# A change to a kernel

A Trainium2 kernel in raw Bass. Each change is traced through the code before it is run; then its result is given, and at the end why.

## The inputs

From the reference program:

~~~python
kernel_name = 'mk_seq_preln_d1_jaxref_r2_d8caa2'
_drawn_inputs = setup_inputs
def setup_inputs(seed: int=0):
    np.random.seed(seed)
    _w = jnp.asarray
    def _L0_attn_setup():
        import jax, jax.numpy as jnp
        import numpy as np
        EMBED_DIM = 512
        NUM_HEADS = 16
        HEAD_DIM = EMBED_DIM // NUM_HEADS
        FEATURE_EPS = 1e-06
        DEN_EPS = 1e-06
        key = jax.random.key(seed)
        k_x, k_qw, k_qb, k_ow, k_ob = jax.random.split(key, 5)
        b, l = (2, 1024)
        x = jax.random.normal(k_x, (b, l, EMBED_DIM), dtype=jnp.float32)
        s = 1.0 / np.sqrt(EMBED_DIM)
        qkv_w = jax.random.uniform(k_qw, (3 * EMBED_DIM, EMBED_DIM), minval=-s, maxval=s, dtype=jnp.float32)
        qkv_b = jax.random.uniform(k_qb, (3 * EMBED_DIM,), minval=-s, maxval=s, dtype=jnp.float32)
        out_w = jax.random.uniform(k_ow, (EMBED_DIM, EMBED_DIM), minval=-s, maxval=s, dtype=jnp.float32)
        out_b = jax.random.uniform(k_ob, (EMBED_DIM,), minval=-s, maxval=s, dtype=jnp.float32)
        return {'x': x, 'qkv_w': qkv_w, 'qkv_b': qkv_b, 'out_w': out_w, 'out_b': out_b}
    _L0_attn_in = _L0_attn_setup()
    def _L0_ffn_setup():
        import jax, jax.numpy as jnp
        import numpy as np
        EPS = 1e-05
        key = jax.random.key(seed)
        kx, kw, kb = jax.random.split(key, 3)
        B, S, K, N = (8, 4096, 512, 512)
        x = jax.random.normal(kx, (B, S, K), dtype=jnp.float32)
        W = jax.random.normal(kw, (N, K), dtype=jnp.float32) * 0.02
        weight_scale = jnp.maximum(jnp.max(jnp.abs(W), axis=1, keepdims=True) / 127.0, EPS)
        weight_int8 = jnp.clip(jnp.round(W / weight_scale), -128, 127).astype(jnp.int8)
        bias = jax.random.normal(kb, (N,), dtype=jnp.float32) * 0.01
        return {'x': x, 'weight_int8': weight_int8, 'weight_scale': weight_scale, 'bias': bias}
    _L0_ffn_in = _L0_ffn_setup()
    _d = {'L0_attn_x': _L0_attn_in['x'], 'L0_attn_qkv_w': _L0_attn_in['qkv_w'], 'L0_attn_qkv_b': _L0_attn_in['qkv_b'], 'L0_attn_out_w': _L0_attn_in['out_w'], 'L0_attn_out_b': _L0_attn_in['out_b'], 'L0_ffn_weight_int8': _L0_ffn_in['weight_int8'], 'L0_ffn_weight_scale': _L0_ffn_in['weight_scale'], 'L0_ffn_bias': _L0_ffn_in['bias']}
    _x0 = _d['L0_attn_x']
    _d['L0_attn_x'] = jax.random.normal(jax.random.fold_in(jax.random.key(seed), 1), (8, 1024, 512), dtype=_x0.dtype)
    del _x0
    return _d
def setup_inputs(seed=0):
    import zlib
    import numpy as np
    out = dict(_drawn_inputs(seed))
    spreads = {}
    factors = {'L0_attn_qkv_b': 3.677, 'L0_ffn_bias': 6.282}
    for name, (base, spread) in spreads.items():
        noise = np.random.default_rng([zlib.crc32(name.encode()), seed]).standard_normal(out[name].shape)
        drawn = base * np.exp(spread * noise) if base else spread * noise
        out[name] = jnp.asarray(drawn.astype(out[name].dtype))
    for name, factor in factors.items():
        out[name] = (out[name] * factor).astype(out[name].dtype)
    return out
~~~

## The kernel

This version passes the check below. Parts that the changes do not touch are left out, as marked.

~~~python
from contextlib import ExitStack
import numpy as np
import concourse.bass as bass
from concourse import mybir
ALU = mybir.AluOpType
ACT = mybir.ActivationFunctionType
AX = mybir.AxisListType
F32 = mybir.dt.float32
F32R = mybir.dt.float32r
BF16 = mybir.dt.bfloat16
F16 = mybir.dt.float16
I8 = mybir.dt.int8
I32 = mybir.dt.int32
I16 = mybir.dt.int16
P = 128
# ... lines 16 to 21 left out
SCALE_FLOOR = 1e-20
EXPONENT_BITS = 0x7F800000
def build(nc, x, qkv_wt, qkv_b, qk_b, out_wt, out_b, ffn_wt, ffn_scale, ffn_bias, out):
    B, L, E = x.shape
    HEADS = 16
    D = E // HEADS
    EC = E // P
    CHUNK = P
    CB = L // CHUNK
    GROUP = 2
    GT = GROUP * CHUNK
    N = B * CB
    HG = HEADS // 4
    QK = 2 * HG
    PAIRS = QK // 2
    VW = D + 1
    HB = HEADS // 2
    APART = HB - 1
# ... lines 40 to 53 left out
    BIAS_PARTS = (0, P // 2, 3 * P // 4)
# ... lines 55 to 64 left out
    SCORE_FACTOR = SCORE_TOP / (D * QK_TOP ** 2)
# ... lines 66 to 68 left out
    with ExitStack() as top:
        def sem(name):
            return top.enter_context(nc.semaphore(name))
        def buf(stack, name, shape, dt=F32):
            return stack.enter_context(nc.sbuf_tensor(name, shape, dt))
        ident = buf(top, "ident", [P, P])
        ident_bf = buf(top, "ident_bf", [P, P], BF16)
        ident_half = buf(top, "ident_half", [P, P], F16)
# ... lines 77 to 92 left out
        w_hi = buf(top, "w_hi", [P, EC, 3 * E], F16)
        w_lo = buf(top, "w_lo", [P, EC, 3 * E], F16)
# ... lines 95 to 142 left out
        sums_ready = sem("sums_ready")
        sums_read = sem("sums_read")
        bounds_ready = sem("bounds_ready")
        power_step = sem("power_step")
        ident_half_ready = sem("ident_half_ready")
        kt_ready = sem("kt_ready")
        kn_done = sem("kn_done")
        o_ready = sem("o_ready")
        den_ready = sem("den_ready")
        rden_ready = sem("rden_ready")
        attn_ready = sem("attn_ready")
        low_copied = sem("low_copied")
        num_ready = sem("num_ready")
# ... lines 156 to 163 stand in the diff
        at_hi_done = sem("at_hi_done")
        at_lo_done = sem("at_lo_done")
        op_ready = sem("op_ready")
        x1_ready = sem("x1_ready")
        stats2_ready = sem("stats2_ready")
        x1_read = sem("x1_read")
        moments_step = sem("moments_step")
        var_ready = sem("var_ready")
        roots_ready = sem("roots_ready")
        inverses_ready = sem("inverses_ready")
        refined = sem("refined")
        refine_step = sem("refine_step")
        last_scaled = sem("last_scaled")
# ... lines 177 to 190 left out
        def upto(c, per=1, k=None):
            return c * per + (per if k is None else k)
        def updates_state(c):
            return 0 <= c < N and c % CB < CB - 1
        def updates(c):
            return c - c // CB
        block = top.enter_context(nc.Block())
        with ExitStack() as one:
            wo_hi = buf(one, "wo_hi", [P, EC, E], F16)
            wo_lo = buf(one, "wo_lo", [P, EC, E], F16)
# ... lines 201 to 214 left out
            xt_hi = buf(one, "xt_hi", [P, 2, EC, GT], F16)
            xt_lo = buf(one, "xt_lo", [P, 2, EC, GT], F16)
            relu = buf(one, "relu", [P, 4, GT])
            f_t = buf(one, "f_t", [P, QK, GT])
            v1 = buf(one, "v1", [P, 2, GROUP, HEADS, VW])
            v_halves = buf(one, "v_halves", [P, 2, GROUP, HEADS, 2, VW], F16)
            v_hi, v_lo = v_halves[:, :, :, :, 0, :], v_halves[:, :, :, :, 1, :]
            halves_of = x1_ring[:, RING // 2:RING, :].rearrange("p t n -> p (t n)").bitcast(F16).rearrange(
                "p (a b r g t) -> p a b r g t", a=2, b=2, r=4, g=HG)
            am_hi, am_lo = halves_of[:, 0], halves_of[:, 1]
            qk_hi = buf(one, "qk_hi", [P, 2, QK, GT], F16)
            qk_lo = buf(one, "qk_lo", [P, 2, QK, GT], F16)
            stack = buf(one, "stack", [P, 2, 2, HEADS, GT], F16)
            slab = stack[:, :, :, :, :].rearrange("p b a h t -> p (b a h t)")
            stage = [slab.bitcast(F32)[:, at * EC * E:(at + 1) * EC * E].rearrange("p (c n) -> p c n", c=EC) for at in (2, 1, 3)]
# ... lines 230 to 243 left out
            qk_scale = buf(one, "qk_scale", [P, 2])
            w_scale = buf(one, "w_scale", [P, 3])
            wo_bound = buf(one, "wo_bound", [P, 1])
            wo_power = buf(one, "wo_power", [P, 1])
            wo_inverse = buf(one, "wo_inverse", [P, 1])
            wo_scale = buf(one, "wo_scale", [P, 1])
            out_unscale = buf(one, "out_unscale", [P, 1])
            eps_scaled = buf(one, "eps_scaled", [P, 2])
            a_scale = buf(one, "a_scale", [P, 1])
            v_scale = buf(one, "v_scale", [P, 1])
            den_eps = buf(one, "den_eps", [P, 1])
            v_bias_scaled = buf(one, "v_bias_scaled", [P, E])
# ... lines 256 to 265 stand in the diff
            num = buf(one, "num", [P, 2, APART, D])
            at_hi = buf(one, "at_hi", [P, EC, P], F16)
            at_lo = buf(one, "at_lo", [P, EC, P], F16)
            stats2 = buf(one, "stats2", [P, 2, 6])
            def bank(name, shape):
                return one.enter_context(nc.psum_tensor(name, shape, F32))
            unit = bank("unit", [P, 2, 512])
            sc = bank("sc", [P, 2, HG, CHUNK])
            o_st = bank("o_st", [P, 3, 512])
            o, st = o_st[:, 0:2, :], o_st[:, 2, :]
            o_flat = o_st[:, :, :].rearrange("p a n -> p (a n)")
            o_parts = [o_flat[:, a * 512:a * 512 + 2 * HB * VW].rearrange("p (s h w) -> p s h w", s=2, w=VW) for a in range(2)]
# ... lines 278 to 291 left out
            def _(sp):
# ... lines 293 to 321 left out
                def stack_part(g, kq, n, since=1):
# ... lines 323 to 325 left out
                    units = slice(kq * HG, (kq + 1) * HG)
# ... lines 327 to 330 left out
                    src = qk_hi if part == "hi" else qk_lo
                    for r in range(4):
                        sp.dma_start(stack[s * D:(s + 1) * D, g % 2, kq, r * HG:(r + 1) * HG, :],
                                     src[r * D:(r + 1) * D, g % 2, units, :]).then_inc(stacked[kq][g % 2], 16)
# ... lines 335 to 384 left out
                for t in range(RING):
                    if t == RING // 2:
                        sp.wait_ge(o_ready, upto(N - 1, 2))
# ... lines 388 to 391 left out
            def _(pool):
# ... lines 393 to 396 left out
                pool.affine_select(out=ident[:, :], in_=ident[:, :], compare_op=ALU.not_equal, fill=1.0,
                                   base=0, pattern=[[-1, P]], channel_multiplier=1).then_inc(pool_consts, 1)
                pool.memset(part_of[:, :], 0.0).then_inc(part_of_ready, 1)
                for n, at in enumerate(BIAS_PARTS):
                    pool.wait_ge(part_of_ready, n + 1)
                    pool.affine_select(out=part_of[:, :], in_=part_of[:, :], compare_op=ALU.not_equal, fill=1.0,
                                       base=-at, pattern=[[-1, 3]], channel_multiplier=1).then_inc(part_of_ready, 1)
                def add_bias(c, since=AHEAD):
# ... lines 405 to 409 left out
                    pool.tensor_tensor(xs[:, c % CB, :], xs[:, c % CB, :], o_bias[:, :], ALU.add).then_inc(xb_ready, 1)
                def refine_rstd(g, since=3):
# ... lines 412 to 419 left out
                    pool.tensor_scalar(t2[:, :], t1[:, :], -0.5 * X_TOP, 1.5 * X_TOP, ALU.mult, ALU.add).then_inc(ln_step, 1)
                    pool.wait_ge(ln_step, g * LN_STEPS + 4)
                    pool.tensor_tensor(rstd[:, :], r0[:, :], t2[:, :], ALU.mult).then_inc(ln_step, 1)
                def split_qk(g, p, since=1):
# ... lines 424 to 427 left out
                    pool.tensor_tensor(qk_lo[:, g % 2, own, :], f_t[:, own, :], qk_hi[:, g % 2, own, :], ALU.subtract
                                       ).then_inc(qk_lo_done, 1)
                def split_values(c, since=GROUP):
                    if not since <= c < N:
                        return
                    at = (slice(None), c // GROUP % 2, c % GROUP)
                    pool.wait_ge(v_hi_done, upto(c))
                    pool.tensor_tensor(v_lo[at], v1[at], v_hi[at], ALU.subtract).then_inc(v_lo_done, 1)
                def mask(c, r):
                    if not 0 <= c < N:
                        return
                    pool.wait_ge(sc_low, upto(c, 4, r + 1))
                    pool.nop(nofuse=True)
                    pool.affine_select(out=am_hi[:, c % 2, r, :, :], in_=am_hi[:, c % 2, r, :, :], compare_op=ALU.is_ge, fill=0.0,
                                       base=0, pattern=[[0, HG], [1, CHUNK]], channel_multiplier=-1)
                    pool.affine_select(out=am_lo[:, c % 2, r, :, :], in_=am_lo[:, c % 2, r, :, :], compare_op=ALU.is_ge, fill=0.0,
                                       base=0, pattern=[[0, HG], [1, CHUNK]], channel_multiplier=-1).then_inc(masked, 1)
# ... lines 445 to 471 stand in the diff
                refine_rstd(1, 0)
                split_qk(0, 1, 0)
                split_qk(0, 2, 0)
# ... lines 475 to 481 stand in the diff
                mask(0, 2)
                split_qk(1, 1)
                mask(0, 3)
                mask(1, 0)
                split_qk(1, 2)
                split_qk(1, 3)
                split_values(1, 0)
                mask_state(0)
                mask(1, 1)
                refine_rstd(3)
                split_state(0)
                mask(1, 2)
# ... lines 494 to 595 left out
                def refine(cols, turn):
# ... lines 597 to 601 left out
                    pool.tensor_scalar(root_and_terms[:, cols], root_and_terms[:, cols], -0.5, 1.5, ALU.mult, ALU.add).then_inc(refine_step, 1)
# ... lines 603 to 607 left out
            def _(pe):
# ... lines 609 to 624 left out
                def project_qk(g, i, since=1, dst=None):
                    if not since <= g < N // GROUP:
                        return
                    f = ((i + HG) % QK) * P
# ... lines 629 to 633 left out
                    for n, (k, wp, xp) in enumerate(terms):
                        if g == 0 and i % HG == 0 and n % (3 * HALF) == 0:
                            pe.wait_ge(w_lo_done, 2 * (i // HG) + k // HALF + 1)
# ... lines 637 to 652 left out
                def transpose_keys(c):
                    if not updates_state(c):
                        return
                    par, at = place(c)
                    dst = take_bank("kt", c % GROUP, kn_done, updates(c) + 1).bitcast(F16)
# ... lines 658 to 660 left out
                    for p, part in enumerate((qk_hi, qk_lo)):
                        for g in range(HG):
                            mm = pe.transpose(dst[:, (p * HG + g) * P:(p * HG + g + 1) * P], part[:, par, g, at], ident_half[:, :])
                    mm.then_inc(kt_ready, 1)
                def scores(c, r):
                    if not 0 <= c < N:
                        return
                    par, at = place(c)
                    if r == 0 and c % GROUP == 0:
                        pe.wait_ge(stacked[0][par], (c // (2 * GROUP) + 1) * STACK_DMAS * 16)
                        pe.wait_ge(stacked[1][par], (c // (2 * GROUP) + 1) * STACK_DMAS * 16)
                    if 4 * c + r >= 2:
                        pe.wait_ge(sc_low, 4 * c + r - 1)
                    for n in range(HG):
                        h = n * HG + r
                        mm = pe.matmul(sc[:, r % 2, n, :], stack[0:3 * D, par, 0, h, at], stack[0:3 * D, par, 1, h, at],
# ... lines 677 to 697 left out
                    pe.wait_ge(at_lo_done, upto(c))
                    terms = [(k, wp, xp) for k in range(EC) for wp, xp in ((wo_hi, at_hi), (wo_lo, at_hi), (wo_hi, at_lo))]
                    for n, (k, wp, xp) in enumerate(terms):
                        mm = pe.matmul(out_bank(c), xp[:, k, :], wp[:, k, :], start=(n == 0), stop=(n == len(terms) - 1))
                    mm.then_inc(op_ready, 1)
                def outputs(c, half):
                    if not 0 <= c < N:
                        return
                    par, at = place(c)
                    if half == 0:
                        if c > 0:
                            pe.wait_ge(attn_ready, upto(c - 1))
                        pe.wait_ge(v_lo_done, upto(c))
# ... lines 711 to 724 stand in the diff
                        dst = o[:, half, n * VW:(n + 1) * VW]
                        if n < APART:
                            pe.matmul(o_parts[half][:, :, n, :], high, v_halves[:, par, c % GROUP, h, :, :],
                                      start=clear, stop=False, skip_group_check=True)
                        else:
                            pe.matmul(dst, high, v_hi[:, par, c % GROUP, h, :], start=False, stop=False, skip_group_check=True)
                            pe.matmul(dst, high, v_lo[:, par, c % GROUP, h, :], start=False, stop=False, skip_group_check=True)
                        mm = pe.matmul(dst, low, v_hi[:, par, c % GROUP, h, :], start=False, stop=(n == HB - 1), skip_group_check=True)
                        clear = False
                    mm.then_inc(o_ready, 1)
                def keys_values(c):
                    if not updates_state(c):
                        return
                    par, _at = place(c)
                    pe.wait_ge(kn_done, updates(c) + 1)
                    pe.wait_ge(v_lo_done, upto(c))
                    if updates(c) > 0:
                        pe.wait_ge(s_added, updates(c))
                    for g in range(HG):
                        for a in range(4):
                            pe.matmul(st[a * D:(a + 1) * D, 2 * g * VW:2 * (g + 1) * VW].rearrange("p (s w) -> p s w", w=VW),
                                      kn[:, 0, g, a * D:(a + 1) * D], v_halves[:, par, c % GROUP, 4 * g + a, :, :],
                                      start=(g == 0), stop=False, skip_group_check=True)
                        for a in range(4):
                            mm = pe.matmul(st[a * D:(a + 1) * D, (2 * g + 1) * VW:2 * (g + 1) * VW], kn[:, 1, g, a * D:(a + 1) * D],
                                           v_hi[:, par, c % GROUP, 4 * g + a, :], start=False, stop=(g == HG - 1), skip_group_check=True)
                    mm.then_inc(st_ready, 1)
                pe.wait_ge(pool_consts, 4)
                def sum_squares(n):
                    dst = sum_banks[n]
                    for i in range(EC):
                        pe.wait_ge(squares_ready[n][i // HALF], 1)
                        pe.matmul(dst, ones_bf[:, :], squares[n][:, i, :], start=(i == 0), stop=False, skip_group_check=True)
                    pe.wait_ge(bias_squared, 1)
                    pe.matmul(dst, ones_bf[0:1, :], bias_squares[0:1, n * E:(n + 1) * E],
                              start=False, stop=True, skip_group_check=True).then_inc(sums_ready, 1)
# ... lines 761 to 973 left out
            def _(act):
# ... lines 975 to 981 left out
                def split_x(c, since=AHEAD, src=None):
# ... lines 983 to 990 left out
                    act.activation(xt_hi[:, c // GROUP % 2, :, c % GROUP * P:(c % GROUP + 1) * P],
                                   src.rearrange("p (c n) -> p c n", c=EC), ACT.Copy).then_inc(xt_hi_done, 1)
                def features(g, i, since=1, src=None):
                    if not since <= g < N // GROUP:
                        return
                    f = (i + HG) % QK
# ... lines 997 to 1002 left out
                def split_qk(g, p, since=1):
                    if not since <= g < N // GROUP:
                        return
                    at, own = slice(2 * p % 4, 2 * p % 4 + 2), slice(2 * p, 2 * p + 2)
# ... lines 1007 to 1009 left out
                    if g > 1 and p == 0:
                        act.wait_ge(kt_ready, updates(GROUP * g - 2))
                    if g > 1:
                        act.wait_ge(o_ready, upto(GROUP * g - 3, 2))
                    act.wait_ge(qk_done, g * QK + 2 * p + 2)
                    act.activation(f_t[:, own, :], relu[:, at, :], ACT.Identity, bias=eps_scaled[:, side:side + 1]).then_inc(qk_eps_done, 1)
                    act.activation(qk_hi[:, g % 2, own, :], relu[:, at, :], ACT.Identity, bias=eps_scaled[:, side:side + 1]
                                   ).then_inc(qk_hi_done, 1)
                def split_values(c, since=GROUP):
                    if not since <= c < N:
                        return
                    at = (slice(None), c // GROUP % 2, c % GROUP)
                    if c >= AHEAD:
                        act.wait_ge(o_ready, upto(c - AHEAD, 2))
                        act.wait_ge(st_ready, updates(c - AHEAD + 1))
                    act.wait_ge(v_done, upto(c))
                    act.activation(v_hi[at], v1[at], ACT.Copy).then_inc(v_hi_done, 1)
                def copy_scores(c, r):
                    if not 0 <= c < N:
                        return
                    if r == 0 and c >= 2:
                        act.wait_ge(o_ready, upto(c - 2, 2))
                    act.wait_ge(sc_ready, upto(c, 4, r + 1))
                    act.activation(am_hi[:, c % 2, r, :, :], sc[:, r % 2, :, :], ACT.Copy, scale=SCORE_FACTOR).then_inc(sc_copied, 1)
                def copy_keys(c):
                    if not updates_state(c):
                        return
                    if updates(c) > 0:
                        act.wait_ge(st_ready, updates(c))
                    act.wait_ge(kt_ready, updates(c) + 1)
                    act.activation(kn[:, :, :, :], unit[:, unit_bank[("kt", c % GROUP)], :].bitcast(F16).rearrange(
                        "p (a g n) -> p a g n", a=2, g=HG), ACT.Copy).then_inc(kn_done, 1)
                def split_state(c):
                    if not updates_state(c):
# ... lines 1044 to 1051 stand in the diff
                    if c > 0:
                        act.wait_ge(num_ready, upto(c - 1))
                    act.wait_ge(o_ready, upto(c, 2))
                    act.activation(num[:, :, :, :], o[:, :, HB * VW:(HB + APART) * VW].rearrange("p a (h w) -> p a h w", w=VW)[:, :, :, 0:D],
                                   ACT.Copy).then_inc(low_copied, 1)
                def early_roots():
                    act.wait_ge(var_ready, 1)
                    act.activation(root_and_terms[:, 0:EARLY], ve_all[:, 0:EARLY], ACT.Sqrt).then_inc(roots_ready, 1)
                def late_roots():
                    act.wait_ge(var_ready, 2)
                    act.activation(root_and_terms[:, EARLY:N], ve_all[:, EARLY:N], ACT.Sqrt).then_inc(roots_ready, 1)
                def split_attn(c):
                    if not 0 <= c < N:
                        return
                    act.wait_ge(at_ready, upto(c))
                    act.activation(at_hi[:, :, :], out_bank(c).rearrange("p (c n) -> p c n", c=EC), ACT.Copy).then_inc(at_hi_done, 1)
# ... lines 1068 to 1070 left out
                def high_out():
                    act.wait_ge(out_step, OUT_STEPS)
                    act.activation(wo_hi[:, :, :], wo_stage, ACT.Copy, scale=wo_scale[:, 0:1]).then_inc(wo_hi_done, 1)
# ... lines 1074 to 1080 left out
                def high_half(n, h):
                    own = slice(HALF * h, HALF * (h + 1))
                    act.wait_ge(power_step, SCALE_AT[WEIGHT_ORDER.index(n)])
                    act.activation(w_hi[:, own, n * E:(n + 1) * E], stage[n][:, own, :], ACT.Copy,
# ... lines 1085 to 1088 left out
                def copy_idents():
                    act.wait_ge(pool_consts, 4)
                    act.activation(ident_half[:, :], ident[:, :], ACT.Copy).then_inc(ident_half_ready, 1)
                    act.activation(ident_bf[:, :], ident[:, :], ACT.Copy).then_inc(ffn_w_ready, 1)
                def first_features(i):
                    act.wait_ge(power_step, FEATURES_AT[i // HG])
# ... lines 1095 to 1097 left out
                def stack_first(n):
# ... lines 1099 to 1101 left out
                    for r in range(4):
                        act.dma_start(stack[s * D:(s + 1) * D, 0, 1, r * HG:(r + 1) * HG, :],
                                      qk_hi[r * D:(r + 1) * D, 0, HG:QK, :]).then_inc(stacked[1][0], 16)
                def convert_ffn():
                    act.wait_ge(consts_loaded[6], 16)
                    act.activation(ffn_w[:, :, :], ffn_i8.bitcast(I8), ACT.Copy).then_inc(ffn_w_ready, 1)
# ... lines 1108 to 1334 left out
            def _(dve):
                def ln_moments(g, since=3):
# ... lines 1337 to 1348 left out
                    dve.tensor_scalar(ve[:, :], mv[:, :, 1], LN_EPS, None, ALU.add).then_inc(ln_var, 1)
# ... lines 1350 to 1354 left out
                def ln_normalise(g, since=2):
# ... lines 1356 to 1358 left out
                    for c in (GROUP * g, GROUP * g + 1):
# ... lines 1360 to 1362 left out
                        dve.tensor_scalar(xn[:, j, :], xs[:, c % CB, :], mv[:, j, 0:1], rstd[:, j:j + 1],
                                          ALU.subtract, ALU.mult).then_inc(xn_ready, 1)
                def split_x(c, since=AHEAD, src=None):
# ... lines 1366 to 1369 left out
                    par, at = c // GROUP % 2, slice(c % GROUP * P, (c % GROUP + 1) * P)
                    dve.wait_ge(xt_hi_done, upto(c))
                    dve.tensor_tensor(xt_lo[:, par, :, at], src.rearrange("p (c n) -> p c n", c=EC),
                                      xt_hi[:, par, :, at], ALU.subtract).then_inc(xt_lo_done, 1)
                def finish_values(g, j, since=1):
# ... lines 1375 to 1382 left out
                    dve.tensor_tensor(v1[:, g % 2, j, :, 0:D],
                                      unit[:, unit_bank[("v", j)], :].rearrange("p (h d) -> p h d", h=HEADS),
                                      v_bias_scaled[:, :].rearrange("p (h d) -> p h d", h=HEADS), ALU.add).then_inc(v_done, 1)
                def split_scores(c, r):
# ... lines 1387 to 1389 left out
                    dve.scalar_tensor_tensor(out=am_lo[:, c % 2, r, :, :], in0=sc[:, r % 2, :, :], scalar=SCORE_FACTOR,
                                             in1=am_hi[:, c % 2, r, :, :], op0=ALU.mult, op1=ALU.subtract).then_inc(sc_low, 1)
                def split_attn(c):
# ... lines 1393 to 1395 left out
                    dve.tensor_tensor(at_lo[:, :, :], out_bank(c).rearrange("p (c n) -> p c n", c=EC),
                                      at_hi[:, :, :], ALU.subtract).then_inc(at_lo_done, 1)
                def residual(c):
# ... lines 1399 to 1402 left out
                    dve.scalar_tensor_tensor(out=xs[:, c % CB, :], in0=out_bank(c), scalar=out_unscale[:, 0:1], in1=xs[:, c % CB, :],
                                             op0=ALU.mult, op1=ALU.add).then_inc(x1_ready, 1)
# ... lines 1405 to 1416 left out
                def early_moments():
                    early = slice(0, EARLY)
                    dve.wait_ge(x1_read, EARLY)
                    dve.tensor_scalar(ve_all[:, early], all_stats[:, early, 1], LN_EPS, None, ALU.add).then_inc(var_ready, 1)
                    dve.tensor_tensor(above_and_far[:, early], all_stats[:, early, 2], all_stats[:, early, 0], ALU.subtract).then_inc(moments_step, 1)
                    dve.tensor_tensor(below_and_most[:, early], all_stats[:, early, 0], all_stats[:, early, 3], ALU.subtract).then_inc(moments_step, 1)
# ... lines 1423 to 1435 left out
                def last_moments():
# ... lines 1437 to 1443 left out
                    dve.tensor_scalar(ve_all[:, late], all_stats[:, late, 1], LN_EPS, None, ALU.add).then_inc(var_ready, 1)
# ... lines 1445 to 1449 left out
                    dve.tensor_tensor(above_and_far[:, late], all_stats[:, late, 2], all_stats[:, late, 0], ALU.subtract).then_inc(moments_step, 1)
                    dve.wait_ge(moments_step, 9)
                    dve.tensor_tensor(below_and_most[:, late], all_stats[:, late, 0], all_stats[:, late, 3], ALU.subtract).then_inc(moments_step, 1)
# ... lines 1453 to 1459 left out
                def normalise(c):
                    if not 0 <= c < N:
                        return
                    dve.wait_ge(low_copied, upto(c))
                    dve.tensor_scalar(den[:, :, :], o[:, :, 0:HB * VW].rearrange("p a (h w) -> p a h w", w=VW)[:, :, :, D],
                                      den_eps[:, 0:1], 1.0 / AT_TOP, ALU.max, ALU.mult).then_inc(den_ready, 1)
                    dve.wait_ge(den_ready, upto(c))
                    dve.reciprocal(rden[:, :, :], den[:, :, :]).then_inc(rden_ready, 1)
                    whole = o[:, :, 0:HB * VW].rearrange("p a (h w) -> p a h w", w=VW)[:, :, :, 0:D]
                    dve.tensor_tensor(whole[:, :, 0:APART, :], whole[:, :, 0:APART, :], num[:, :, :, :], ALU.add).then_inc(num_ready, 1)
                    if c > 0:
                        dve.wait_ge(at_ready, upto(c - 1))
                    dve.wait_ge(rden_ready, upto(c))
# ... lines 1473 to 1478 stand in the diff
                    dve.wait_ge(st_ready, updates(c) + 1)
                    if updates(c) > 0:
                        dve.wait_ge(s_masked, updates(c))
                    own = state[:, :, :, :].rearrange("p g s w -> p (g s w)")
                    new = st[:, 0:2 * HG * VW]
                    if c % CB == 0:
                        ins = dve.tensor_scalar(own, new, SCORE_FACTOR, None, ALU.mult)
                    else:
                        ins = dve.scalar_tensor_tensor(out=own, in0=new, scalar=SCORE_FACTOR, in1=own, op0=ALU.mult, op1=ALU.add)
                    ins.then_inc(s_added, 1)
                n = [0]
                def step(ins):
                    n[0] += 1
                    ins.then_inc(power_step, 1)
# ... lines 1493 to 1500 left out
                def scale_weights(k):
                    dve.wait_ge(bounds_ready, WEIGHT_ORDER.index(k) + 1)
                    own = slice(k, k + 1)
                    if k < 2:
                        step(dve.tensor_scalar(largest[:, own], bounds[:, own], FEATURE_EPS, None, ALU.add))
# ... lines 1506 to 1511 left out
                def scale_features(k):
                    at = slice(k * HG, (k + 1) * HG)
                    step(dve.tensor_scalar(qk_scale[:, k:k + 1], inverse[:, k:k + 1], QK_TOP, None, ALU.mult))
                    dve.wait_ge(consts_loaded[0], 16)
                    step(dve.tensor_scalar(qk_bias_scaled[:, at], qk_bias[:, at], qk_scale[:, k:k + 1], None, ALU.mult))
                    step(dve.tensor_scalar(eps_scaled[:, k:k + 1], qk_scale[:, k:k + 1], FEATURE_EPS, None, ALU.mult))
                    assert n[0] == FEATURES_AT[WEIGHT_ORDER.index(k)]
                def scale_values():
                    step(dve.tensor_scalar(v_scale[:, :], inverse[:, 2:3], V_TOP, None, ALU.mult))
                    step(dve.tensor_scalar(a_scale[:, :], inverse[:, 0:1], inverse[:, 1:2], SCORE_TOP / D, ALU.mult, ALU.mult))
# ... lines 1522 to 1525 left out
                def low_half(k, h):
                    own = slice(HALF * h, HALF * (h + 1))
                    dve.wait_ge(w_hi_done, 2 * WEIGHT_ORDER.index(k) + h + 1)
                    dve.scalar_tensor_tensor(out=w_lo[:, own, k * E:(k + 1) * E], in0=stage[k][:, own, :],
                                             scalar=w_scale[:, k:k + 1], in1=w_hi[:, own, k * E:(k + 1) * E],
                                             op0=ALU.mult, op1=ALU.subtract).then_inc(w_lo_done, 1)
# ... lines 1532 to 1539 left out
                def scale_out():
                    m = [0]
                    def out_of(ins):
                        m[0] += 1
                        ins.then_inc(out_step, 1)
# ... lines 1545 to 1553 left out
                def low_out():
                    dve.wait_ge(wo_hi_done, 1)
                    dve.scalar_tensor_tensor(out=wo_lo[:, :, :], in0=wo_stage, scalar=wo_scale[:, 0:1], in1=wo_hi[:, :, :],
                                             op0=ALU.mult, op1=ALU.subtract).then_inc(wo_lo_done, 1)
                def prepare_bias(step):
# ... lines 1559 to 1562 left out
                    if step == 0:
                        dve.wait_ge(consts_loaded[4], 16)
                        ins = dve.tensor_scalar(is_zero, w_safe[:, :], 0.0, SCALE_FLOOR, ALU.is_equal, ALU.mult)
                    elif step == 1:
                        ins = dve.tensor_tensor(w_safe[:, :], w_safe[:, :], is_zero, ALU.add)
                    elif step < 4:
                        half = slice((step - 2) * E // 2, (step - 1) * E // 2)
                        ins = dve.reciprocal(w_inverse[:, half], w_safe[:, half])
                    elif step == 4:
                        dve.wait_ge(consts_loaded[5], 16)
                        ins = dve.tensor_tensor(fb_left[:, :], fb_left[:, :], w_inverse, ALU.mult)
                    elif step == 5:
                        ins = dve.tensor_copy(fb_parts[:, :], fb_left[:, :])
                    else:
                        at = BIAS_PARTS[(step - 4) // 2]
                        if step % 2 == 0:
                            ins = dve.tensor_tensor(fb_left[at:P, :], fb_left[at:P, :], fb_parts[at:P, :], ALU.subtract)
                        else:
                            ins = dve.tensor_copy(fb_parts[at:P, :], fb_left[at:P, :])
                    ins.then_inc(bias_step, 1)
# ... lines 1583 to 1617 left out
                ln_moments(3)
                split_scores(0, 3)
                largest_out_sum()
                split_scores(1, 0)
                split_x(4)
                scale_out()
                split_scores(1, 1)
                finish_values(1, 0)
                add_to_state(0)
                ln_inverse(3)
                finish_values(1, 1)
                split_x(5)
                low_out()
                normalise(0)
                split_scores(1, 2)
                split_scores(1, 3)
                split_scores(2, 0)
                add_to_state(1)
                split_attn(0)
                split_scores(2, 1)
                normalise(1)
                split_scores(2, 2)
                ln_normalise(3)
                split_scores(2, 3)
                split_scores(3, 0)
# ... lines 1643 to 1648 stand in the diff
                split_attn(1)
                split_x(7)
# ... lines 1651 to 1656 stand in the diff
                split_scores(4, 0)
                x1_moments(1)
                split_attn(2)
                split_scores(4, 1)
                ln_moments(4)
                split_scores(4, 2)
# ... lines 1663 to 1668 stand in the diff
                finish_values(3, 0)
                split_scores(5, 0)
                add_to_state(4)
                split_scores(5, 1)
                split_attn(3)
                finish_values(3, 1)
                x1_moments(2)
                split_scores(5, 2)
                split_x(9)
# ... lines 1678 to 1683 stand in the diff
                split_attn(4)
                split_scores(6, 1)
                split_scores(6, 2)
                ln_moments(5)
                ln_inverse(5)
# ... lines 1689 to 1694 stand in the diff
                finish_values(4, 0)
                split_scores(7, 0)
                split_scores(7, 1)
                finish_values(4, 1)
                split_attn(5)
                for n in range(6, N - 6, GROUP):
                    g = n // GROUP
                    split_scores(n + 1, 2)
                    split_scores(n + 1, 3)
                    split_x(n + 5)
                    normalise(n)
# ... lines 1706 to 1711 stand in the diff
                    add_to_state(n + 1)
                    split_attn(n)
                    split_scores(n + 2, 1)
                    ln_moments(g + 3)
                    split_scores(n + 2, 2)
                    if n == -GROUP:
                        square_out()
                    prepare_bias(g - 4)
                    ln_inverse(g + 3)
                    ln_normalise(g + 3)
                    split_scores(n + 2, 3)
                    if n == -GROUP:
                        largest_out_sum()
                    normalise(n + 1)
                    split_x(n + 6)
# ... lines 1727 to 1732 stand in the diff
                    split_scores(n + 3, 1)
                    finish_values(g + 2, 1)
                    split_attn(n + 1)
                x1_moments(N - 8)
                split_scores(N - 5, 2)
                split_x(N - 1)
                split_scores(N - 5, 3)
# ... lines 1740 to 1745 stand in the diff
                split_scores(N - 4, 3)
                split_scores(N - 3, 0)
                split_attn(N - 6)
# ... lines 1749 to 1754 stand in the diff
                finish_values(N // GROUP - 1, 0)
                x1_moments(N - 6)
                split_scores(N - 3, 3)
                finish_values(N // GROUP - 1, 1)
# ... lines 1759 to 1764 stand in the diff
                x1_moments(N - 5)
                split_scores(N - 2, 2)
                add_to_state(N - 2)
                split_attn(N - 4)
                normalise(N - 3)
# ... lines 1770 to 1775 stand in the diff
                split_scores(N - 1, 2)
# ... lines 1777 to 1787 stand in the diff
                residual(N - 1)
                last_moments()
        with ExitStack() as two:
            ROUNDS = N // RING
            DEEP = 4
            SELECT_STEPS = 8
            def seen(i, t):
                return i * RING + (t + 1)
            all_max = buf(two, "all_max", [P, 1])
            x_scale = buf(two, "x_scale", [P, 1])
            inv_scale = buf(two, "inv_scale", [P, 1])
            affine = buf(two, "affine", [P, 2, N])
# ... lines 1800 to 1843 left out
            def _(pool):
                def add_residual(i, t, first, last):
# ... lines 1846 to 1849 left out
                    pool.tensor_tensor(res[:, t % RING, :], y[:, t % DEEP, :], tile_x1(t, last), ALU.add).then_inc(res_ready, 1)
# ... lines 1851 to 1855 left out
            def _(pe):
# ... lines 1857 to 1879 left out
                pe.transpose(acc[0][:, 0:P], row_max[:, 0:1].to_broadcast([P, P]), ident[:, :]).then_inc(rows_turned, 1)
# ... lines 1881 to 1891 left out
            def _(act):
# ... lines 1893 to 1902 left out
                def turn_out(i, t, first):
# ... lines 1904 to 1906 left out
                    act.activation(xq_t[:, t % DEEP, :, :], tp[t % DEEP][:, 0:EC, :], ACT.Copy).then_inc(xq_t_ready, 1)
# ... lines 1908 to 1917 left out
            def _(dve):
# ... lines 1919 to 1937 left out
                def select(ins):
                    m[0] += 1
                    ins.then_inc(select_step, 1)
                    dve.wait_ge(select_step, m[0])
                def split_inverse():
                    select(dve.tensor_copy(inv_parts[:, 0:1], inv_scale[:, :]))
                    select(dve.tensor_tensor(inv_left[:, :], inv_scale[:, :], inv_parts[:, 0:1], ALU.subtract))
                    select(dve.tensor_copy(inv_parts[:, 1:2], inv_left[:, :]))
                    select(dve.tensor_tensor(inv_left[:, :], inv_left[:, :], inv_parts[:, 1:2], ALU.subtract))
                def fill_row():
# ... lines 1948 to 1950 left out
                    select(dve.tensor_reduce(inv_sum[:, :], inv_own[:, :], AX.X, ALU.add))
                    select(dve.tensor_scalar(one_row[:, :], ident[:, :], 0.0, inv_sum[:, 0:1], ALU.mult, ALU.add))
# ... lines 1953 to 1982 left out
                def last_tile(i, t):
# ... lines 1984 to 1987 left out
                    dve.tensor_tensor(res[:, t % RING, :], acc[t % DEEP][:, :], tile_x1(t, True), ALU.add).then_inc(last_ready, 1)
# ... lines 1989 to 1991 left out
def kernel(L0_attn_x, L0_attn_qkv_w, L0_attn_qkv_b, L0_attn_out_w, L0_attn_out_b, L0_ffn_weight_int8,
# ... lines 1993 to 1996 left out
    E = L0_attn_x.shape[-1]
# ... lines 1998 to 2009 left out
    ins = [nc.dram_tensor(name, a.shape, mybir.dt.from_np(a.dtype), kind="ExternalInput").ap() for name, a in arrays.items()]
    out = nc.dram_tensor("out", arrays["x"].shape, F32, kind="ExternalOutput").ap()
    build(nc, *ins, out)
    r = run_bass_kernel_spmd(nc, [arrays], core_ids=[0])
    return r.results[0]["out"]
~~~

## The check

Each version is built for the chip and then run in the instruction-level simulator with its race detector on. The run must end, and the outputs must be finite and agree with the reference within bounds. A version can fail by a data race, a semaphore race, a deadlock, NaN or inf, wrong values, a read of memory that it has not written, or a refusal by the build. The simulator fills memory that was never written with NaN and refuses most reads of bytes that still belong to an earlier tile.

## Change 1, to the kernel above

~~~diff
--- before.py
+++ after.py
@@ -156,8 +156,8 @@
         st_ready = sem("st_ready")
         s_added = sem("s_added")
         s_masked = sem("s_masked")
-        s_summed = sem("s_summed")
-        own_head_ready = sem("own_head_ready")
+        s_spread = sem("s_spread")
+        s_high_spread = sem("s_high_spread")
         s_hi_done = sem("s_hi_done")
         s_lo_done = sem("s_lo_done")
         at_ready = sem("at_ready")
@@ -256,10 +256,9 @@
             kn = buf(one, "kn", [P, 2, HG, P], F16)
             state = buf(one, "state", [P, HG, 2, VW])
             s_sum = buf(one, "s_sum", [P, HG, VW])
-            own_head = buf(one, "own_head", [P, HG, 4, VW])
-            s_own = buf(one, "s_own", [P, HG, 4, VW])
-            s_hi = buf(one, "s_hi", [P, 2, HG, 4, VW], F16)
-            s_lo = buf(one, "s_lo", [P, 2, HG, 4, VW], F16)
+            s_hi = buf(one, "s_hi", [P, HG, VW], F16)
+            s_lo = buf(one, "s_lo", [P, HG, VW], F16)
+            s_stack = buf(one, "s_stack", [P, 2, 4, HG, VW], F16)
             den = buf(one, "den", [P, 2, HB])
             rden = buf(one, "rden", [P, 2, HB])
             attn = buf(one, "attn", [P, HEADS, D])
@@ -445,27 +444,18 @@
                 def mask_state(c):
                     if not updates_state(c):
                         return
-                    if c == 0:
-                        pool.wait_ge(own_head_ready, 3)
                     pool.wait_ge(s_added, updates(c) + 1)
                     if updates(c) > 0:
                         pool.wait_ge(s_lo_done, updates(c))
-                    pool.tensor_tensor(s_sum[:, :, :], state[:, :, 0, :], state[:, :, 1, :], ALU.add).then_inc(s_summed, 1)
-                    pool.wait_ge(s_summed, updates(c) + 1)
-                    pool.tensor_tensor(s_own[:, :, :, :], s_sum[:, :, :].unsqueeze(2).to_broadcast([P, HG, 4, VW]), own_head[:, :, :, :], ALU.mult).then_inc(s_masked, 1)
+                        pool.wait_ge(s_high_spread, updates(c))
+                    pool.tensor_tensor(s_sum[:, :, :], state[:, :, 0, :], state[:, :, 1, :], ALU.add).then_inc(s_masked, 1)
                 def split_state(c):
                     if not updates_state(c):
                         return
+                    if updates(c) > 0:
+                        pool.wait_ge(s_spread, updates(c))
                     pool.wait_ge(s_hi_done, updates(c) + 1)
-                    pool.tensor_tensor(s_lo[:, c % 2], s_own[:, :, :, :], s_hi[:, c % 2], ALU.subtract).then_inc(s_lo_done, 1)
-                def make_own_head():
-                    pool.memset(own_head[:, :, :, :], 1.0).then_inc(own_head_ready, 1)
-                    pool.wait_ge(own_head_ready, 1)
-                    pool.affine_select(out=own_head[:, :, :, :], in_=own_head[:, :, :, :], compare_op=ALU.is_ge, fill=0.0,
-                                       base=0, pattern=[[0, HG], [-D, 4], [0, VW]], channel_multiplier=1).then_inc(own_head_ready, 1)
-                    pool.wait_ge(own_head_ready, 2)
-                    pool.affine_select(out=own_head[:, :, :, :], in_=own_head[:, :, :, :], compare_op=ALU.is_ge, fill=0.0,
-                                       base=D - 1, pattern=[[0, HG], [D, 4], [0, VW]], channel_multiplier=-1).then_inc(own_head_ready, 1)
+                    pool.tensor_tensor(s_lo[:, :, :], s_sum[:, :, :], s_hi[:, :, :], ALU.subtract).then_inc(s_lo_done, 1)
                 refine_rstd(0, 0)
                 add_bias(0, 0)
                 split_qk(0, 0, 0)
@@ -475,7 +465,6 @@
                 split_qk(0, 3, 0)
                 refine_rstd(2, 0)
                 split_qk(1, 0)
-                make_own_head()
                 split_values(0, 0)
                 mask(0, 0)
                 mask(0, 1)
@@ -711,14 +700,13 @@
                     pe.wait_ge(masked, upto(c, 4, 2 * half + 2))
                     clear = True
                     if c % CB > 0:
-                        pe.wait_ge(s_lo_done, updates(c))
-                        for i in range(2):
-                            g = 2 * half + i
-                            for qp, sp_ in ((qk_hi, s_hi), (qk_hi, s_lo), (qk_lo, s_hi)):
-                                pe.matmul(o[:, half, i * 4 * VW:(i + 1) * 4 * VW], qp[:, par, HG + g, at],
-                                          sp_[:, (c - 1) % 2, g, :, :].rearrange("p h w -> p (h w)"),
-                                          start=clear, stop=False, skip_group_check=True)
-                                clear = False
+                        pe.wait_ge(s_high_spread, updates(c))
+                        pe.wait_ge(s_spread, updates(c))
+                        for n in range(HB):
+                            g, a = 2 * half + n // HG, n % HG
+                            pe.matmul(o[:, half, n * VW:(n + 1) * VW], stack[0:3 * D, par, 1, a * HG + g, at],
+                                      s_stack[0:3 * D, (c - 1) % 2, a, g, :], start=clear, stop=False, skip_group_check=True)
+                            clear = False
                     for n in range(HB):
                         h = half * HB + n
                         high, low = am_hi[:, c % 2, h // HG, h % HG, :], am_lo[:, c % 2, h // HG, h % HG, :]
@@ -1044,8 +1032,13 @@
                         return
                     if c > 0:
                         act.wait_ge(o_ready, upto(c - 1, 2))
+                    if updates(c) > 0:
+                        act.wait_ge(s_spread, updates(c))
                     act.wait_ge(s_masked, updates(c) + 1)
-                    act.activation(s_hi[:, c % 2], s_own[:, :, :, :], ACT.Copy).then_inc(s_hi_done, 1)
+                    act.activation(s_hi[:, :, :], s_sum[:, :, :], ACT.Copy).then_inc(s_hi_done, 1)
+                    for a in range(4):
+                        ins = act.activation(s_stack[0:D, c % 2, a, :, :], s_sum[a * D:(a + 1) * D, :, :], ACT.Copy)
+                    ins.then_inc(s_high_spread, 1)
                 def copy_low(c):
                     if not 0 <= c < N:
                         return
@@ -1473,6 +1466,18 @@
                     dve.wait_ge(num_ready, upto(c))
                     dve.tensor_tensor(attn[:, :, :].rearrange("p (a h) d -> p a h d", a=2), whole,
                                       rden[:, :, :].unsqueeze(3).to_broadcast([P, 2, HB, D]), ALU.mult).then_inc(attn_ready, 1)
+                def spread_state(c):
+                    if not updates_state(c):
+                        return
+                    if c > 0:
+                        dve.wait_ge(o_ready, upto(c - 1, 2))
+                    dve.wait_ge(s_hi_done, updates(c) + 1)
+                    for a in range(4):
+                        dve.tensor_copy(s_stack[D:2 * D, c % 2, a, :, :], s_hi[a * D:(a + 1) * D, :, :])
+                    dve.wait_ge(s_lo_done, updates(c) + 1)
+                    for a in range(4):
+                        ins = dve.tensor_copy(s_stack[2 * D:3 * D, c % 2, a, :, :], s_lo[a * D:(a + 1) * D, :, :])
+                    ins.then_inc(s_spread, 1)
                 def add_to_state(c):
                     if not updates_state(c):
                         return
@@ -1643,6 +1648,7 @@
                 split_x(6)
                 add_to_state(2)
                 residual(0)
+                spread_state(1)
                 split_scores(3, 1)
                 finish_values(2, 0)
                 finish_values(2, 1)
@@ -1651,6 +1657,7 @@
                 normalise(2)
                 x1_moments(0)
                 residual(1)
+                spread_state(2)
                 split_scores(3, 2)
                 split_scores(3, 3)
                 add_to_state(3)
@@ -1663,6 +1670,7 @@
                 split_scores(4, 3)
                 ln_inverse(4)
                 residual(2)
+                spread_state(3)
                 ln_normalise(4)
                 split_x(8)
                 normalise(3)
@@ -1678,6 +1686,7 @@
                 normalise(4)
                 split_scores(5, 3)
                 residual(3)
+                spread_state(4)
                 x1_moments(3)
                 split_scores(6, 0)
                 add_to_state(5)
@@ -1689,6 +1698,7 @@
                 ln_normalise(5)
                 split_x(10)
                 residual(4)
+                spread_state(5)
                 split_scores(6, 3)
                 add_to_state(6)
                 normalise(5)
@@ -1706,6 +1716,7 @@
                     if n == 0:
                         low_out()
                     residual(n - 1)
+                    spread_state(n)
                     x1_moments(n - 2)
                     x1_moments(n - 1)
                     split_scores(n + 2, 0)
@@ -1727,6 +1738,7 @@
                     if n == -GROUP:
                         scale_out()
                     residual(n)
+                    spread_state(n + 1)
                     add_to_state(n + 2)
                     split_scores(n + 3, 0)
                     finish_values(g + 2, 0)
@@ -1740,6 +1752,7 @@
                 normalise(N - 6)
                 split_scores(N - 4, 0)
                 residual(N - 7)
+                spread_state(N - 6)
                 split_scores(N - 4, 1)
                 split_scores(N - 4, 2)
                 add_to_state(N - 5)
@@ -1749,6 +1762,7 @@
                 x1_moments(N - 7)
                 normalise(N - 5)
                 residual(N - 6)
+                spread_state(N - 5)
                 add_to_state(N - 4)
                 split_scores(N - 3, 1)
                 split_scores(N - 3, 2)
@@ -1759,6 +1773,7 @@
                 split_attn(N - 5)
                 normalise(N - 4)
                 residual(N - 5)
+                spread_state(N - 4)
                 add_to_state(N - 3)
                 split_scores(N - 2, 0)
                 split_scores(N - 2, 1)
@@ -1770,6 +1785,7 @@
                 split_scores(N - 2, 3)
                 split_scores(N - 1, 0)
                 residual(N - 4)
+                spread_state(N - 3)
                 split_scores(N - 1, 1)
                 x1_moments(N - 4)
                 split_attn(N - 3)
@@ -1777,11 +1793,13 @@
                 split_scores(N - 1, 3)
                 normalise(N - 2)
                 residual(N - 3)
+                spread_state(N - 2)
                 x1_moments(N - 3)
                 split_attn(N - 2)
                 normalise(N - 1)
                 early_moments()
                 residual(N - 2)
+                spread_state(N - 1)
                 split_attn(N - 1)
                 x1_moments(N - 2)
                 early_rows()
~~~

### Trace

1. The hunks, in the diff's order.
 - Semaphores: `s_summed` and `own_head_ready` go; `s_spread` and `s_high_spread` come.
 - Buffers: `own_head`, `s_own` and the two-slot `s_hi`/`s_lo` go. Single-slot `s_hi`/`s_lo` `[P, HG, VW]` and `s_stack` `[P, 2, 4, HG, VW]` come.
 - Pool `mask_state`: one add into `s_sum`, with a new wait on `s_high_spread`. Pool `split_state`: a new wait on `s_spread`, and `s_lo` now comes from `s_sum`. `make_own_head` and its call go.
 - PE `outputs`: state matmuls now contract `3 * D` rows of `stack` against `s_stack`, waiting on `s_high_spread` and `s_spread`.
 - ACT `split_state`: a new wait on `s_spread`; it writes `s_hi` and four slices of `s_stack[0:D]`.
 - DVE: a new `spread_state`, which writes `s_stack[D:3*D]`.
 - DVE schedule: calls of `spread_state` after calls of `residual`.

2. Constants: L is 1024, so CB = 8; B is 8, so N = 64. HEADS = 16, D = 32, HG = 4, HB = 8, VW = 33. `updates_state(c)` holds except at c = 7, 15, ..., 63. `updates(c) = c - c // 8`: updates(0) = 0, updates(1) = 1, updates(2) = 2, updates(7) = 7, updates(8) = 7.

3. Space and removed names. Old per-partition bytes: `own_head` 2112, `s_own` 2112, `s_hi` and `s_lo` 2112 each, together 8448. New: `s_hi` and `s_lo` 264 each, `s_stack` 2·4·4·33·2 = 2112, together 2640. SBUF use falls. The removed semaphores were waited on only in the removed Pool lines as far as the printed code shows; two go and two come. Closed.

4. Are the new operands legal? ACT reads `s_sum[a * D:(a + 1) * D]`, starting at partitions 0, 32, 64, 96, and writes partitions 0 to 31. DVE writes partitions 32 to 63 and 64 to 95 from one SBUF input each. The Trainium skill's hang rule on VectorE concerns two SBUF inputs in different quadrants; each copy has one. The matmul takes both operands at partitions 0:96, as `scores` already does with `stack[0:3 * D, ...]`, and both are F16. Its output is `[128, 33]` fp32, inside one 2 KiB bank. Nothing refuses here.

5. Is the head index right? In `outputs`, half 1, n = 5: g = 2 + 1 = 3, a = 1, and head h = 13 = 4·3 + 1. `stack_part` puts partition group r of unit g into slot `r * HG + g`, so the slot `a * HG + g` = 7 holds head 4·3 + 1 = 13. `keys_values` puts head 4g + a on partitions a·D of group g, which ACT moves to `s_stack[0:D, ., a, g]`. The heads agree, and `stack[..., 1, ...]` is the query side, since `split_qk` data with units HG:QK goes to index 1 in `stack_first`. Which rows of `stack` hold the high and low query parts is set in left-out lines, so the pairing with rows (hi, hi, lo) of `s_stack` cannot be settled from the print.

6. Accumulation flags: `clear` is True only for n = 0 of each half, so only the first matmul in bank `o[:, half]` clears the written bits; the other seven write disjoint columns and overwrite, and the later products on those columns add. By the Trainium skill's page on PSUM that is the sound idiom for groups sharing a bank. Closed.

7. The semaphore protocol, first trip, c = 0. DVE `add_to_state(0)` raises `s_added` to 1. Pool `mask_state(0)` skips both waits under `updates(c) > 0`, and raises `s_masked` to 1. ACT `split_state(0)` skips `s_spread` because updates(0) = 0, waits `s_masked` ≥ 1, raises `s_hi_done` to 1, then `s_high_spread` to 1. Pool `split_state(0)` waits `s_hi_done` ≥ 1 and raises `s_lo_done` to 1. The reuse of `s_sum` by `mask_state(1)` waits `s_lo_done` ≥ 1 and `s_high_spread` ≥ 1, which cover Pool's and ACT's reads; ScalarE is FIFO per the Trainium skill, so the increment on the fourth copy follows the other three. No race here.

8. Who raises `s_spread` to 1? The only increment is the last line of `spread_state`: `ins.then_inc(s_spread, 1)`. For the protocol to run, `spread_state(0)` must supply the first one. The added calls, in order, are `spread_state(1)`, (2), (3), (4), (5), then in `for n in range(6, N - 6, GROUP)` the calls `spread_state(n)` and `spread_state(n + 1)`, covering 6 to 57, then N - 6 to N - 1, which is 58 to 63. No added line reads `spread_state(0)`.

9. Could a left-out line call it? The function and its semaphore first exist in this diff, so every call must be a `+` line. The hunk offsets confirm that none is hidden: the hunk at 1473 goes to 1466 and adds 12 lines, giving +5, and the next hunk goes from 1643 to 1648, exactly +5. Between them stand `add_to_state(0)`, `normalise(0)`, `normalise(1)` and the rest, unchanged. The call for c = 0 is absent.

10. The consequence, followed by values. DVE reaches `spread_state(1)` after `residual(0)`, if not stopped before. It waits `o_ready` ≥ upto(0, 2) = 2, then `dve.wait_ge(s_hi_done, updates(c) + 1)`, that is ≥ 2. `s_hi_done` is 1 after step 7. The second increment comes from ACT `split_state(1)`, which first executes `act.wait_ge(s_spread, updates(c))` with updates(1) = 1. `s_spread` is 0. So ACT waits for DVE's `spread_state` and DVE waits for ACT's `split_state(1)`: a cycle.

11. Is the stop met even earlier? PE `outputs(1, 0)` has c % CB = 1, so `pe.wait_ge(s_spread, updates(c))` needs ≥ 1 and blocks with `s_spread` at 0. Then `o_ready` stays at 2 and ACT's `copy_low(1)`, which needs `o_ready` ≥ 4, cannot go on. DVE `normalise(1)` waits `low_copied` ≥ upto(1) = 2, and it stands in the DVE order before `residual(0)` and `spread_state(1)`. So DVE is stopped already at `normalise(1)`, before the point named in step 10, with the same missing increment at the root. Step 10 is corrected in place only; no other increment of `s_spread` exists on any engine.

12. Could a race be reported before the stop? `outputs(0, ·)` reads no state, since 0 % CB is 0. No PE instruction reads `s_stack`, and no new state matmul reads `stack`, before the blocked wait in `outputs(1, 0)`. ACT's `s_hi` rewrite for c = 1 is itself blocked by `s_spread`. The new writes that do run are ordered by the waits of step 7. Whether `stack` reuse waits for the new PE reads depends on left-out lines of `stack_part`, but those reads never issue.

13. Weighing. The missing spread of chunk 0 holds on every schedule: PE stops at `outputs(1, 0)`, DVE at `normalise(1)`, ACT and Pool behind them. The pairing of query parts and the reuse of `stack` are unseen and would only be met later. The forecast is a kernel that builds and then hangs in the simulator, early in the first sequence.

Verdict before the run: it deadlocks (chance of passing: 2 in 100).

### Result

The version deadlocked.

~~~text
DeadlockException: Deadlock detected!
simulate(): machine quiescent with 46 timeline(s) still parked — deadlock:
  core 0 I-124: parked on SemWait { wait: SyncWait { sync_type: semaphore, id: 159, ant_name: Some("qk_hi_done"), wait_mode: sem_ge_imm, wait_value: Some(10), wait_reg: None }, receive_overhead_ns: 0 }
  core 0 I-17395: parked on SemWait { wait: SyncWait { sync_type: semaphore, id: 200, ant_name: Some("o_ready"), wait_mode: sem_ge_imm, wait_value: Some(4), wait_reg: None }, receive_overhead_ns: 4 }
  core 0 I-1814: parked on SemWait { wait: SyncWait { sync_type: semaphore, id: 159, ant_name: Some("qk_hi_done"), wait_mode: sem_ge_imm, wait_value: Some(9), wait_reg: None }, receive_overhead_ns: 35 }
  core 0 I-20955: parked on SemWait { wait: SyncWait { sync_type: semaphore, id: 214, ant_name: Some("at_hi_done"), wait_mode: sem_ge_imm, wait_value: Some(1), wait_reg: None }, receive_overhead_ns: 7 }
  core 0 I-4512: parked on SemWait { wait: SyncWait { sync_type: semaphore, id: 209, ant_name: Some("s_spread"), wait_mode: sem_ge_imm, wait_value: Some(1), wait_reg: None }, receive_overhead_ns: 29 }
[cut]
~~~

## Trying a fix

Steps 8 and 9 found the fault: no `spread_state(0)`. The report, cut after five timelines, shows `s_spread` ≥ 1, as in `outputs(1, 0)`; `o_ready` ≥ 4, likely ACT's `split_qk(2, 0)`; and `at_hi_done` ≥ 1, likely `split_attn(0)`, earlier than step 11's `normalise(1)`. The missing call must precede `split_attn(0)`.

~~~diff
--- before.py
+++ after.py
@@ -1639,4 +1639,5 @@
                 split_scores(2, 0)
                 add_to_state(1)
+                spread_state(0)
                 split_attn(0)
                 split_scores(2, 1)
~~~

The call needs `s_hi_done` and `s_lo_done` at 1. Pool likely stood at `split_qk(2, 0)`, `qk_hi_done` ≥ 9, beyond `split_state(0)`, so both counts were reached. All later chunks have calls. Reuse of `stack` is held through `qk_hi_done`, since ACT `split_qk` waits on `o_ready` of the group's last chunk. The row pairing in left-out lines, and a later cycle in the engines' orders, remain the risks; a pass is likely. Chance of passing: 87 in 100.

The patched version deadlocked.

~~~text
DeadlockException: Deadlock detected!
simulate(): machine quiescent with 48 timeline(s) still parked — deadlock:
  core 0 I-172: parked on SemWait { wait: SyncWait { sync_type: semaphore, id: 219, ant_name: Some("x1_read"), wait_mode: sem_ge_imm, wait_value: Some(2), wait_reg: None }, receive_overhead_ns: 0 }
  core 0 I-17491: parked on SemWait { wait: SyncWait { sync_type: semaphore, id: 180, ant_name: Some("sc_ready"), wait_mode: sem_ge_imm, wait_value: Some(17), wait_reg: None }, receive_overhead_ns: 8 }
  core 0 I-17493: parked on DeviceAcquire { device: Engine { engine: Activation, component: WAIT_STAGE }, role: OTHER, parts: DeviceParts { mask: 65535, mode: 0 } }
  core 0 I-17495: parked on DeviceAcquire { device: Engine { engine: Activation, component: WAIT_STAGE }, role: OTHER, parts: DeviceParts { mask: 65535, mode: 0 } }
[cut]
~~~

### A second try, on top of the first

The first fault is gone: chunks 0 and 1 evidently went through, and another fault that it hid now shows. In the cut message, `sc_ready` ≥ 17 is ACT's `copy_scores(4, 0)`. PE `scores(4, 0)` first waits `sc_low` ≥ 15, raised by `split_scores(3, 2)`. `x1_read` ≥ 2 awaits `x1_moments(1)`, later on DVE. So DVE likely stands at the added `spread_state(2)`, in front of `split_scores(3, 2)`, waiting for `s_hi_done` or `s_lo_done` ≥ 3. Those splits likely stand behind `copy_scores(4, 0)` on ACT or `mask(3, 2)` on Pool. The call must follow `split_scores(3, 3)`, whose copies ACT has passed, yet precede `add_to_state(3)`. `spread_state(5)` likewise precedes `split_scores(6, 3)`, and `spread_state(3)` holds up `ln_normalise(4)`; both move down.

~~~diff
--- before.py
+++ after.py
@@ -1659,7 +1659,7 @@
                 x1_moments(0)
                 residual(1)
-                spread_state(2)
                 split_scores(3, 2)
                 split_scores(3, 3)
+                spread_state(2)
                 add_to_state(3)
                 split_scores(4, 0)
@@ -1672,8 +1672,8 @@
                 ln_inverse(4)
                 residual(2)
-                spread_state(3)
                 ln_normalise(4)
                 split_x(8)
                 normalise(3)
+                spread_state(3)
                 finish_values(3, 0)
                 split_scores(5, 0)
@@ -1700,6 +1700,6 @@
                 split_x(10)
                 residual(4)
+                split_scores(6, 3)
                 spread_state(5)
-                split_scores(6, 3)
                 add_to_state(6)
                 normalise(5)
~~~

Both score splits now run first, raising `sc_low` to 16 and freeing `scores(4, 0)` and `scores(4, 1)`. The later moves add no wait: `outputs(4, 0)` and `outputs(6, 0)` already need `normalise(3)` and `normalise(5)` through `attn_ready`, and the next state splits need the following `add_to_state`. If ACT's `split_state(2)` stands even later, or a call in the loop or tail meets the same cycle, it still hangs. The left-out engine orders keep this uncertain. Chance of passing: 57 in 100.

The patched version passed the check.

The pass confirms that the count now starts at chunk 0 and that the later calls no longer close a cycle in the simulator; the patched version was not run on a chip. The patch cures the hang and keeps the change whole. The moves of chunks 2, 3 and 5 ran together in this try, so it proves none alone. That the call "must follow `split_scores(3, 3)`" "yet precede `add_to_state(3)`" is not shown; the ACT, Pool and PE orders behind it are in left-out lines and were guessed. `spread_state(N - 1)` remains and does nothing.

## Why change 1 failed

A wait for ≥ 1 needs one increment that does not itself depend on the waiter; this follows from the kernel's waits by count. Before the change `outputs(1, ...)` waited on `s_lo_done`, which Pool raised for chunk 0 with no DVE call for the state after `add_to_state(0)`.

The second rule: on an engine that executes in order, a wait stands in front of all the code after it. A call must not wait for a count that needs work placed behind that call. The first try's run shows such a stop; that `spread_state(2)` in front of `split_scores(3, 2)` made it is likely, since the ACT and Pool orders are left out and three calls moved at once.

A chip would hang as well on the missing count, since no engine raises it. Not run on a chip.

The trace in hindsight. The forecast was right. Step 8 decided it, and step 9 confirmed that no call is hidden.

Step 11 is false in "DVE is stopped already at `normalise(1)`", and step 13 repeats it. In DVE order `split_attn(0)` stands before `normalise(1)`, and the unmet `at_hi_done` ≥ 1 is likely its wait. The root is unchanged.

The trace stopped at the missing call and did not follow the positions of the later ones; the first try's run showed a second deadlock there. Steps 5 and 12 left the query rows of `stack` and its reuse to unprinted lines; the patched version's pass settles both for the simulator's check only.

To carry over. When a change adds a per-chunk producer whose semaphore is waited on by count, match its call list against every chunk that the waits count, the first included: a missing call leaves that count and every later one short by one. Then check each call's place in its engine's order: its waits must not need work that stands behind it.
